# A change to a kernel

A Trainium2 kernel in Tile for eight cores. Each change is traced through the code before it is run; then its result is given, and at the end why.

## The inputs

From the reference program:

~~~python
kernel_name = 'mk_seq_postln_d1_jaxref_r8_5fa99a'
~~~

The reference program's inputs, by name, type and shape, before any split over the cores:

~~~text
L0_attn_x: bfloat16 [8, 512, 128]
L0_attn_W_in: bfloat16 [512, 128]
L0_attn_conv_w: bfloat16 [256, 1, 4]
L0_attn_conv_b: bfloat16 [256]
L0_attn_W_xproj: bfloat16 [33, 256]
L0_attn_W_dt: bfloat16 [256, 1]
L0_attn_b_dt: bfloat16 [256]
L0_attn_A_log: bfloat16 [256, 16]
L0_attn_D: bfloat16 [256]
L0_attn_W_out: bfloat16 [128, 256]
L0_ffn_Wr: bfloat16 [128, 8]
L0_ffn_W1: bfloat16 [8, 128, 512]
L0_ffn_W2: bfloat16 [8, 512, 128]
~~~

## The kernel

This version passes the check below.

~~~python
import random
import concourse.bass as bass
from concourse import mybir
BF = mybir.dt.bfloat16
F32 = mybir.dt.float32
U32 = mybir.dt.uint32
Op = mybir.AluOpType
AF = mybir.ActivationFunctionType
P = 128
T = 512
NS = 16
NT = 4
EPS = 1e-5
LAT = 200.0
LAT_SAME = 127.0
WARM = 19
UNM = (False, False, False, True)
DN = (2, 3)
DGT = 36000.0
FILL = (1, 20, 0, 0)
HC_V = {3, 10, 17, 24, 27, 31}
X1_S = (True, True, True, False)
ROUTE = (False, True, False, False)
SEED = 41519
ORDER = [0, 4, 8, 12, 16, 1, 20, 24, 28, 2, 5, 9, 13, 17, 6, 21, 10, 25, 29, 14, 18, 22, 26, 30, 3, 7, 11, 15, 19, 23, 27, 31]
EXPS = [(0, 0, 1), (1, 0, 1), (2, 0, 1), (3, 0, 1), (4, 0, 1), (0, 1, 4), (5, 0, 1), (6, 0, 1), (7, 0, 1), (2, 1, 3), (1, 1, 4), (3, 1, 4), (4, 1, 4), (2, 3, 4), (5, 1, 4), (6, 1, 4), (7, 1, 4)]
A0_POS = 2
NOISE = 500.0
I0_S = (False, True, True, False)
RES_S = (True, True, False, False)
BPOW = 0.0
EPI = (10000.0, 4000.0, 21000.0, 26000.0)
def input_shard_spec():
    return {"L0_attn_x": (("core_a", "core_b", "hbm"), None, None)}
class Graph:
    def __init__(self, pools, free):
        self.tasks, self.pools, self.free, self.bias = [], pools, dict(free), 0.0
    def add(self, eng, dur, emit, deps=(), after=(), alloc=None, frees=None, ready=0.0, bias=0.0):
        self.tasks.append(dict(eng=eng, dur=dur, emit=emit, deps=[d for d in deps if d is not None],
                               after=[d for d in after if d is not None], alloc=alloc,
                               frees=list(frees or ()), ready=ready, bias=bias + self.bias))
        return len(self.tasks) - 1
    def order(self):
        ts = self.tasks
        n = len(ts)
        succ = [[] for _ in range(n)]
        for i, t in enumerate(ts):
            for d in t["deps"]:
                succ[d].append((i, LAT_SAME if ts[d]["eng"] == t["eng"] else LAT))
            for d in t["after"]:
                succ[d].append((i, 0))
        level = [0.0] * n
        deg = [len(x) for x in succ]
        stack = [i for i in range(n) if not deg[i]]
        while stack:
            i = stack.pop()
            for d in ts[i]["deps"] + ts[i]["after"]:
                deg[d] -= 1
                if not deg[d]:
                    stack.append(d)
            level[i] = ts[i]["dur"] + max([lat + level[j] for j, lat in succ[i]], default=0)
        rng = random.Random(SEED)
        prio = [level[i] + ts[i]["bias"] + rng.uniform(-NOISE, NOISE) for i in range(n)]
        left = [len(t["deps"]) + len(t["after"]) for t in ts]
        rdy = [t["ready"] for t in ts]
        avail = {i for i in range(n) if not left[i]}
        slots = {p: [0.0] * k for p, k in self.pools.items()}
        start = [None] * n
        line = {"hc": [i for i in range(n) if ts[i]["alloc"] == "hc"]}
        while avail:
            best = None
            for i in avail:
                t = ts[i]
                r = max(rdy[i], self.free[t["eng"]])
                if t["alloc"]:
                    if not slots[t["alloc"]] or (t["alloc"] in line and line[t["alloc"]][0] != i):
                        continue
                    r = max(r, min(slots[t["alloc"]]))
                if best is None or r < best:
                    best = r
            pick = None
            for i in avail:
                t = ts[i]
                r = max(rdy[i], self.free[t["eng"]])
                if t["alloc"]:
                    if not slots[t["alloc"]] or (t["alloc"] in line and line[t["alloc"]][0] != i):
                        continue
                    r = max(r, min(slots[t["alloc"]]))
                if r <= best and (pick is None or (prio[i], -i) > (prio[pick], -pick)):
                    pick = i
            t = ts[pick]
            avail.discard(pick)
            if t["alloc"]:
                slots[t["alloc"]].remove(min(slots[t["alloc"]]))
            start[pick] = best
            if t["alloc"] in line:
                line[t["alloc"]].pop(0)
            end = best + t["dur"]
            self.free[t["eng"]] = end
            for p in t["frees"]:
                slots[p].append(end + LAT)
            for j, lat in succ[pick]:
                rdy[j] = max(rdy[j], end + lat)
                left[j] -= 1
                if not left[j]:
                    avail.add(j)
        assert all(x is not None for x in start)
        self.start = start
        return sorted(range(n), key=lambda i: (start[i], i))
    def emit(self):
        for i in self.order():
            self.tasks[i]["emit"]()
def kernel(tc, ins, outs):
    nc = tc.nc
    V, S, G, PE, SP = nc.vector, nc.scalar, nc.gpsimd, nc.tensor, nc.sync
    x_in = ins["L0_attn_x"]
    out = outs[0]
    with tc.sbuf_pool(name="const", bufs=1) as cp, tc.sbuf_pool(name="work", bufs=2) as wp, \
            tc.tile_pool(name="dram", bufs=1, space=bass.MemoryType.DRAM) as dp, \
            tc.psum_pool(name="psd", bufs=3) as psd, tc.psum_pool(name="psy", bufs=1) as psy, \
            tc.psum_pool(name="psg", bufs=3) as psg, tc.manual_schedule():
        def gps(name="g"):
            return psg.tile([P, 512], F32, name=name, tag="g")
        def dps(name="d"):
            return psd.tile([P, 512], F32, name=name, tag="db")
        alog = cp.tile([P, 2, NS], BF, name="alog")
        S.dma_start(out=alog[:], in_=ins["L0_attn_A_log"].rearrange("(p h) s -> p h s", h=2))
        x_tok = wp.tile([P, NT, P], BF, name="x_tok", tag="dm")
        SP.dma_start(out=x_tok[:], in_=x_in[0].rearrange("(p n) m -> p n m", n=NT))
        w_in = wp.tile([P, 2, 2, P], BF, name="w_in", tag="dm")
        SP.dma_start(out=w_in[:], in_=ins["L0_attn_W_in"].rearrange("(z p h) m -> p z h m", z=2, h=2))
        cw = cp.tile([P, 2, 4], BF, name="cw")
        SP.dma_start(out=cw[:], in_=ins["L0_attn_conv_w"].rearrange("(p h) o k -> p h (o k)", h=2))
        wx = cp.tile([33, 2 * P], BF, name="wx")
        SP.dma_start(out=wx[:], in_=ins["L0_attn_W_xproj"][:, :])
        cbias = cp.tile([P, 2], BF, name="cbias")
        SP.dma_start(out=cbias[:], in_=ins["L0_attn_conv_b"].rearrange("(p h) -> p h", h=2))
        wdp = cp.tile([P, 2], BF, name="wdp")
        SP.dma_start(out=wdp[:], in_=ins["L0_attn_W_dt"].rearrange("(p h) o -> p (h o)", h=2))
        bdt = cp.tile([P, 2], BF, name="bdt")
        SP.dma_start(out=bdt[:], in_=ins["L0_attn_b_dt"].rearrange("(p h) -> p h", h=2))
        wo = cp.tile([P, 2 * P], BF, name="wo")
        SP.dma_start(out=wo[:], in_=ins["L0_attn_W_out"][:, :])
        dpar = cp.tile([P, 2], BF, name="dpar")
        SP.dma_start(out=dpar[:], in_=ins["L0_attn_D"].rearrange("(p h) -> p h", h=2))
        wr = cp.tile([P, 8], BF, name="wr")
        SP.dma_start(out=wr[:], in_=ins["L0_ffn_Wr"][:, :])
        diagB = cp.tile([P, NT, NS, P], BF, name="diagB")
        W = NS * P
        zd = [dp.tile([P * (W + 1)], BF, name=f"zd{n}") for n in DN]
        ones = cp.tile([P, P], BF, name="ones")
        V.memset(ones[:], 1.0)
        ident = cp.tile([P, P], BF, name="ident")
        G.affine_select(out=ident[:], in_=ones[:], compare_op=Op.is_equal, fill=0.0, base=0,
                        pattern=[[-1, P]], channel_multiplier=1)
        avg = cp.tile([P, P], BF, name="avg")
        V.memset(avg[:], 1.0 / P)
        avgh = cp.tile([P, P], BF, name="avgh")
        G.memset(avgh[:], 0.5 / P)
        half = cp.tile([P, 1], F32, name="half")
        V.memset(half[:], 0.5)
        iota8 = cp.tile([P, 8], F32, name="iota8")
        G.iota(iota8[:], pattern=[[1, 8]], base=0, channel_multiplier=0, allow_small_or_imprecise_dtypes=True)
        mhalf = cp.tile([P, 1], F32, name="mhalf")
        V.memset(mhalf[:], -0.5)
        xT = cp.tile([P, 3 + T], BF, name="xT")
        V.memset(xT[:, 0:3], 0.0)
        at = {}
        for g in range(4):
            for h in range(2):
                at[h, g] = cp.tile([P, NT, 4, P], F32, name=f"a{h}{g}")
                V.memset(at[h, g][:].rearrange("p n s t -> p (n s) t")[:, :, 0:1], 0.0)
        nA = cp.tile([P, 2, NS], F32, name="nA")
        if DN:
            V.memset(diagB[:, 3], 0.0)
        for z in zd:
            SP.dma_start(out=z[:P * W].rearrange("(t x) -> t x", x=W), in_=diagB[:, 3].rearrange("p s t -> p (s t)"))
        S.activation(nA[:], alog[:], AF.Exp)
        warm = dps("warm")
        for _ in range(WARM):
            PE.matmul(warm[:, :P], ones[:], ones[:], start=True, stop=True)
        ps_x = gps("ps_xT")
        for n in range(NT):
            PE.matmul(ps_x[:].rearrange("p (t n) -> p n t", n=NT)[:, n, :], x_tok[:, n, :], ident[:],
                      start=True, stop=True)
        wz = cp.tile([P, 2, P], BF, name="wz")
        ps_w = gps("ps_wz")
        for h in range(2):
            PE.matmul(ps_w[:, h * P:(h + 1) * P], w_in[:, 1, h, :], ident[:], start=True, stop=True)
        tiny = cp.tile([P, 1], F32, name="tiny")
        S.activation(tiny[:], mhalf[:], AF.Silu)
        dk = wp.tile([P, 2, 4, P], BF, name="dk", tag="xm")
        wc = cp.tile([P, 2, 4, P], BF, name="wc")
        pw = [gps("ps_wc0"), dps("ps_wc1")]
        G.affine_select(out=dk[:, 1, 0:3], in_=cw[:, 1, 0:3].unsqueeze(2).broadcast_to([P, 3, P]),
                        compare_op=Op.is_equal, fill=0.0, base=0, pattern=[[0, 3], [-1, P]], channel_multiplier=1)
        G.affine_select(out=dk[:, 0], in_=cw[:, 0, :].unsqueeze(2).broadcast_to([P, 4, P]),
                        compare_op=Op.is_equal, fill=0.0, base=0, pattern=[[0, 4], [-1, P]], channel_multiplier=1)
        V.tensor_scalar(dk[:, 1, 3], ident[:], cw[:, 1, 3:4], None, Op.mult)
        V.tensor_copy(xT[:, 3:], ps_x[:])
        V.tensor_copy(wz[:], ps_w[:, :256].rearrange("p (h d) -> p h d", h=2))
        pz = [gps("ps_z0"), gps("ps_z1")]
        def mm_wc(h, k):
            PE.matmul(pw[h][:, k * P:(k + 1) * P], w_in[:, 0, h, :], dk[:, h, k, :], start=True, stop=True)
        for k in range(4):
            mm_wc(1, k)
        for k in range(2):
            mm_wc(0, k)
        for h in range(2):
            PE.matmul(pz[h][:], wz[:, h, :], xT[:, 3:], start=True, stop=True)
        for k in range(2, 4):
            mm_wc(0, k)
        S.copy(wc[:, 1], pw[1][:].rearrange("p (k d) -> p k d", k=4))
        V.tensor_copy(wc[:, 0], pw[0][:].rearrange("p (k d) -> p k d", k=4))
        xc = cp.tile([P, 2, T], BF, name="xc")
        sz = cp.tile([P, 2, T], BF, name="sz")
        pc = [gps("ps_cv0"), dps("ps_cv1")]
        for h in (1, 0):
            for k in range(4):
                PE.matmul(pc[h][:], wc[:, h, k, :], xT[:, k:k + T], start=(k == 0), stop=(k == 3))
        S.activation(sz[:, 0, :], pz[0][:], AF.Silu)
        S.activation(sz[:, 1, :], pz[1][:], AF.Silu)
        for h in (1, 0):
            S.activation(xc[:, h, :], pc[h][:], AF.Silu, bias=cbias[:, h:h + 1])
        V.tensor_scalar(nA[:], nA[:], -1.0, None, Op.mult)
        ps_wx = dps("ps_wx")
        wxv = wx[:].rearrange("j (d h) -> j h d", h=2)
        for h in range(2):
            PE.matmul(ps_wx[:, h * 33:(h + 1) * 33], wxv[:, h, :], ident[:33, :33], start=True, stop=True)
        wxT = cp.tile([P, 2, 33], BF, name="wxT")
        wdt = cp.tile([P, 2, P], BF, name="wdt")
        wdf = cp.tile([P, 2], F32, name="wdf")
        V.tensor_copy(wdf[:], wdp[:])
        dD = cp.tile([P, 2, P], BF, name="dD")
        idr = cp.tile([P, P + 8], BF, name="idr")
        woT = cp.tile([P, 2, P + 8], BF, name="woT")
        V.tensor_tensor(idr[:, :P], ident[:], avg[:], Op.subtract)
        for h in range(2):
            V.tensor_scalar(dD[:, h, :], ident[:], dpar[:, h:h + 1], None, Op.mult)
        V.tensor_copy(wxT[:], ps_wx[:, :66].rearrange("p (h d) -> p h d", h=2))
        V.tensor_copy(wdt[:], wxT[:, :, 0:1].broadcast_to([P, 2, P]))
        ps_wo = dps("ps_wo")
        wov = wo[:].rearrange("m (d h) -> m h d", h=2)
        PE.matmul(ps_wo[:, 272:280], avgh[:], wr[:], start=True, stop=True)
        ps_dt = gps("ps_dt")
        PE.matmul(ps_dt[:], wdt[:, 1, :], xc[:, 1, :], start=True, stop=False)
        PE.matmul(ps_dt[:], wdt[:, 0, :], xc[:, 0, :], start=False, stop=True)
        bt = cp.tile([P, NT, NS], BF, name="bt")
        ps_bt = dps("ps_bt")
        for n in range(NT):
            for h in range(2):
                PE.matmul(ps_bt[:, n * NS:(n + 1) * NS], xc[:, h, n * P:(n + 1) * P], wxT[:, h, 1:17],
                          start=(h == 0), stop=(h == 1))
        V.tensor_copy(bt[:], ps_bt[:, :64].rearrange("p (n s) -> p n s", n=NT))
        ct = cp.tile([NS, T], BF, name="ct")
        ps_ct = dps("ps_ct")
        for h in range(2):
            PE.matmul(ps_ct[:NS, :], wxT[:, h, 17:33], xc[:, h, :], start=(h == 0), stop=(h == 1))
        V.scalar_tensor_tensor(idr[:, P:], wr[:], 0.5, ps_wo[:, 272:280], Op.mult, Op.subtract)
        V.tensor_copy(ct[:], ps_ct[:NS, :])
        for h in range(2):
            PE.matmul(ps_wo[:, h * 136:(h + 1) * 136], wov[:, h, :], idr[:], start=True, stop=True)
        for _ in range(8):
            PE.matmul(ps_bt[:, 256:384], ones[:], ones[:], start=True, stop=True)
        c_d = dp.tile([NT, NS, P], BF, name="c_d")
        SP.dma_start(out=c_d[:].rearrange("n s t -> s n t"), in_=ct[:].rearrange("s (n t) -> s n t", n=NT))
        cb = []
        for n in range(NT):
            c = cp.tile([P, NS, P], BF, name=f"cb{n}")
            SP.dma_start(out=c[:], in_=c_d[n].unsqueeze(0).broadcast_to([P, NS, P]))
            cb.append(c)
            if n == 1:
                for k, z in enumerate(zd):
                    SP.dma_start(out=z[:].rearrange("(t x) -> t x", x=W + 1)[:, :W].rearrange(
                        "t (s u) -> t s u", u=P)[:, :, 0], in_=bt[:, DN[k]])
            if n in DN:
                SP.dma_start(out=diagB[:, n].rearrange("p s t -> p (s t)"),
                             in_=zd[DN.index(n)][:P * W].rearrange("(t x) -> t x", x=W))
        w1 = cp.tile([P, 8, 512], BF, name="w1")
        SP.dma_start(out=w1[:], in_=ins["L0_ffn_W1"].rearrange("e d h -> d e h"))
        w2 = cp.tile([P, 8, 4, P], BF, name="w2")
        SP.dma_start(out=w2[:], in_=ins["L0_ffn_W2"].rearrange("e (p c) d -> p e c d", c=4))
        delta = [gps("delta0"), gps("delta1")]
        d0 = cp.tile([P, 2, NT], F32, name="d0")
        dx = cp.tile([P, 2, T], BF, name="dx")
        dxT = cp.tile([P, NT, 2, P], BF, name="dxT")
        for h in range(2):
            S.activation(delta[h][:], ps_dt[:], AF.Softplus, bias=bdt[:, h:h + 1], scale=wdf[:, h:h + 1])
        for h in range(2):
            V.tensor_tensor(dx[:, h], delta[h][:], xc[:, h], Op.mult)
            V.tensor_copy(d0[:, h], delta[h][:].rearrange("p (n t) -> p n t", n=NT)[:, :, 0])
        V.tensor_copy(woT[:], ps_wo[:, :272].rearrange("p (h d) -> p h d", h=2))
        def diag_b(n, g):
            s0, s1 = 4 * g, 4 * g + 4
            G.affine_select(out=diagB[:, n, s0:s1], in_=bt[:, n, s0:s1].unsqueeze(2).broadcast_to([P, 4, P]),
                            compare_op=Op.is_equal, fill=0.0, base=0,
                            pattern=[[0, 4], [-1, P]], channel_multiplier=1)
        a0 = cp.tile([P, NT, 8, 4], F32, name="a0")
        res = [cp.tile([P, P], BF, name=f"res{n}") for n in range(NT)]
        every = [cp.tile([P, 8, P], BF, name=f"every{n}") for n in range(NT - 1)]
        every.append(cp.tile([P // 2, 8, 2, P], BF, name="every3"))
        chs = [None] + [cp.tile([P, 8, 4], BF, name=f"ch{n}") for n in range(1, NT)]
        y02 = psy.tile([P, 2, 2, P], F32, name="y02", tag="y02")
        y13 = psy.tile([P, 2, 2, P], F32, name="y13", tag="y13")
        ys = [y02[:, 0], y13[:, 0], y02[:, 1], y02[:, 0]]
        pys = [y13[:, 1, n % 2, :] for n in range(NT)]
        hts, dbs, hcs, dxps = {}, {}, {}, {}
        st8 = [dict() for _ in range(NT)]
        order = [(b // 4, b % 4) for b in ORDER]
        pos = {b: i for i, b in enumerate(order)}
        gr = Graph(dict(g=1, db=3, hc=6), dict(V=20400.0, S=20498.0, G=17900.0, PE=18500.0, SP=0.0, E0=0.0, E1=0.0, E2=0.0, E3=0.0))
        DX, AZ = 20100.0, 20100.0
        def small(d, key, cols=1, dt=F32):
            t = d[key] = wp.tile([P, cols], dt, name=key, tag=key, bufs=3 if cols > 8 else 4)
            return t
        def f_dxt(n):
            t0 = n * P
            ps = dxps[n] = (dps if n % 2 else gps)("ps_dxT")
            for h in range(2):
                PE.matmul(ps[:, h * P:(h + 1) * P], dx[:, h, t0:t0 + P], ident[:], start=True, stop=True)
        def f_dxc(n):
            V.tensor_copy(dxT[:, n], dxps[n][:, :256].rearrange("p (h d) -> p h d", h=2))
        def f_a0(h):
            G.tensor_tensor(a0[:].rearrange("p n (g h) s -> p n h g s", h=2)[:, :, h],
                            d0[:, h].unsqueeze(2).unsqueeze(3).broadcast_to([P, NT, 4, 4]),
                            nA[:, h, :].rearrange("p (g s) -> p g s", g=4).unsqueeze(1).broadcast_to([P, NT, 4, 4]), Op.mult)
        def f_exps(q, lo, hi, s):
            h, g = q % 2, q // 2
            dv = delta[h][:].rearrange("p (n t) -> p n t", n=NT)[:, lo:hi, 1:]
            S.activation(at[h, g][:, lo:hi, s, 1:], dv, AF.Exp, scale=nA[:, h, 4 * g + s:4 * g + s + 1])
        def f_ch(n, lo, hi, eng):
            eng.tensor_tensor(chs[n][:, lo:hi].unsqueeze(3), hts[n - 1][:, lo:hi, :, P - 1:P],
                              a0[:, n, lo:hi].unsqueeze(3), Op.mult)
        def f_db(p, fill):
            q, n = order[p]
            db = dbs[p] = psd.tile([P, 4, P], F32, name="db", tag="db")
            if fill:
                PE.matmul(db[:], ident[:], diagB[:, 0, 0:4, :], start=True, stop=True)
            PE.matmul(db[:], dxT[:, n, q % 2, :], diagB[:, n, 4 * (q // 2):4 * (q // 2) + 4, :],
                      start=True, stop=(n == 0))
        def f_carry(p):
            q, n = order[p]
            PE.matmul(dbs[p][:, :, 0:1], ident[:], chs[n][:, q].unsqueeze(2), start=False, stop=True)
        def f_scan(p):
            q, n = order[p]
            h, g = q % 2, q // 2
            if n not in hts:
                hts[n] = wp.tile([P, 8, 4, P], BF, name=f"ht{n}", tag="ht", bufs=3)
            V.tensor_tensor_scan(hts[n][:, q].rearrange("p s t -> p (s t)"),
                                 at[h, g][:, n].rearrange("p s t -> p (s t)"),
                                 dbs[p][:].rearrange("p s t -> p (s t)"), 0.0, Op.mult, Op.add)
        def f_hc(p, eng):
            q, n = order[p]
            hc = hcs[p] = wp.tile([P, 4, P], BF, name="hc", tag="hc", bufs=6)
            eng.tensor_tensor(hc[:], hts[n][:, q], cb[n][:, 4 * (q // 2):4 * (q // 2) + 4, :], Op.mult)
        def f_sigma(p):
            q, n = order[p]
            h, g = q % 2, q // 2
            if g == 0:
                PE.matmul(ys[n][:, h, :], dD[:, h, :], xc[:, h, n * P:(n + 1) * P],
                          start=(h == 0), stop=False)
            for s in range(4):
                PE.matmul(ys[n][:, h, :], ident[:], hcs[p][:, s, :], start=False, stop=(q == 7 and s == 3))
        def f_yg(n):
            yg = st8[n]["yg"] = wp.tile([P, 2, P], BF, name="yg", tag="yg")
            V.tensor_tensor(yg[:], ys[n], sz[:, :, n * P:(n + 1) * P], Op.mult)
        def f_r1(n):
            r1 = st8[n]["r1"] = gps("r1")
            PE.matmul(r1[:, :136], xT[:, 3 + n * P:3 + (n + 1) * P], idr[:], start=True, stop=False)
            for h in range(2):
                PE.matmul(r1[:, :136], st8[n]["yg"][:, h, :], woT[:, h, :], start=False, stop=(h == 1))
            st8[n]["rt"] = r1
        def f_rt(n):
            rt = small(st8[n], "rt", 136)
            S.copy(rt[:], st8[n]["r1"][:, :136])
        def f_bn(n, src, key):
            V.bn_stats(small(st8[n], key, 6)[:], st8[n][src][:, :P])
        def f_sq(n):
            junk = wp.tile([P, P], BF, name="junk", tag="junk")
            S.activation(junk[:], st8[n]["rt"][:, :P], AF.Square, scale=P ** -0.5, accum_out=small(st8[n], "var")[:])
        def f_max(n):
            V.max(small(st8[n], "m8", 8)[:], st8[n]["rt"][:, P:136])
        def f_idx(n):
            V.max_index(small(st8[n], "i8", 8, U32)[:], st8[n]["m8"][:], st8[n]["rt"][:, P:136])
        def f_aggr(n, key, k):
            V.bn_aggr(small(st8[n], "mv" + k, 2)[:], st8[n][key][:])
        def f_pow(n, k):
            src = st8[n]["var"][:] if k == "a" else st8[n]["mvb"][:, 1:2]
            G.tensor_scalar(small(st8[n], "ve" + k)[:], src, EPS, None, Op.add)
            G.tensor_tensor(small(st8[n], "rs" + k)[:], st8[n]["ve" + k][:], mhalf[:], Op.pow)
        def f_i0(n):
            (S.copy if I0_S[n] and not ROUTE[n] else V.tensor_copy)(small(st8[n], "i0")[:], st8[n]["i8"][:, 0:1])
        def f_oh(n):
            V.tensor_scalar(small(st8[n], "ohf" if UNM[n] else "oh", 8, F32 if UNM[n] else BF)[:], iota8[:],
                            st8[n]["i0"][:], None, Op.is_equal)
            st8[n]["oh"] = st8[n]["ohf" if UNM[n] else "oh"]
        def f_route(n):
            f_max(n)
            f_df(n)
            f_idx(n)
            f_i0(n)
            f_oh(n)
        def f_dm(n):
            dm = st8[n]["dm"] = wp.tile([P, 8, P], BF, name="dm", tag="dm")
            G.affine_select(out=dm[:], in_=st8[n]["oh"][:].unsqueeze(2).broadcast_to([P, 8, P]),
                            compare_op=Op.is_equal, fill=0.0, base=0,
                            pattern=[[0, 8], [-1, P]], channel_multiplier=1)
        def f_nb(n, k):
            V.tensor_scalar(small(st8[n], "nb" + k)[:], st8[n]["mv" + k][:, 0:1], st8[n]["rs" + k][:], -1.0,
                            Op.mult, Op.mult)
        def f_norm(n, src, dst, k, eng):
            d = st8[n]
            if eng == "S":
                S.activation(dst, d[src][:, :P], AF.Identity, bias=d["nb" + k][:], scale=d["rs" + k][:])
            else:
                V.tensor_scalar(dst, d[src][:, :P], d["mv" + k][:, 0:1], d["rs" + k][:], Op.subtract, Op.mult)
        def f_x1(n, eng):
            d = st8[n]
            x1 = d["x1"] = wp.tile([P, P], BF, name="x1", tag="x1", bufs=4)
            if eng == "S":
                S.activation(x1[:], d["rt"][:, :P], AF.Copy, scale=d["rsa"][:])
            else:
                V.tensor_scalar(x1[:], d["rt"][:, :P], d["rsa"][:], None, Op.mult)
        def f_df(n):
            d = st8[n]
            V.tensor_tensor(small(d, "df")[:], d["m8"][:, 0:1], d["m8"][:, 1:2], Op.subtract)
        def f_th(n):
            S.activation(small(st8[n], "th")[:], st8[n]["df"][:], AF.Tanh, scale=st8[n]["rsa"][:])
        def f_wt(n):
            S.activation(small(st8[n], "wt")[:], st8[n]["th"][:], AF.Identity, scale=0.5, bias=half[:])
        def f_px(n, q):
            px = st8[n][f"px{q}"] = gps("px")
            PE.matmul(px[:], st8[n]["x1"][:], st8[n]["dm"][:, 4 * q:4 * q + 4, :], start=True, stop=True)
        def f_xm(n, q):
            d = st8[n]
            if "xm" not in d:
                d["xm"] = wp.tile([P, 8, P], BF, name="xm", tag="xm")
            S.copy(d["xm"][:, 4 * q:4 * q + 4, :], d[f"px{q}"][:].rearrange("p (e t) -> p e t", e=4))
        def f_up(n, e):
            d = st8[n]
            rhs = d["x1T"][:] if UNM[n] else d["xm"][:, e, :]
            ph = d[f"ph{e}"] = gps("ph") if n < 3 else dps("ph")
            for c in range(4):
                PE.matmul(ph[:, c * P:(c + 1) * P], w1[:, e].rearrange("p (j c) -> p c j", c=4)[:, c], rhs,
                          start=True, stop=True)
        def f_gelu(n, e):
            d = st8[n]
            if "ha" not in d:
                d["ha"] = wp.tile([P, 32, P], BF, name="ha", tag="ha")
            S.activation(d["ha"][:, 4 * e:4 * e + 4, :], d[f"ph{e}"][:].rearrange("p (k t) -> p k t", k=4), AF.Gelu)
        def f_down(n, e):
            d = st8[n]
            if UNM[n]:
                d[f"pe{e}"] = gps("pe")
            dst = d[f"pe{e}"][:, :P] if UNM[n] else pys[n]
            for c in range(4):
                PE.matmul(dst, d["ha"][:, 4 * e + c, :], w2[:, e, c, :],
                          start=(c == 0 and (UNM[n] or e == 0)), stop=(c == 3 and (UNM[n] or e == 7)))
        def f_r2(n):
            d = st8[n]
            d["r2"] = wp.tile([P, P], F32, name="r2", tag="r2", bufs=3)
            V.scalar_tensor_tensor(d["r2"][:], pys[n], d["wt"][:], d["x1"][:], Op.mult, Op.add)
        def f_ow(n):
            d = st8[n]
            V.tensor_scalar(small(d, "ow", 8)[:], d["oh"][:], d["wt"][:], None, Op.mult)
        def f_acc(n, e):
            d = st8[n]
            nacc = wp.tile([P, P], F32, name="acc", tag="acc")
            V.scalar_tensor_tensor(nacc[:], d[f"pe{e}"][:, :P], d["ow"][:, e:e + 1],
                                   d["x1"][:] if e == 0 else d["r2"][:], Op.mult, Op.add)
            d["r2"] = nacc
        def f_pt(n):
            pt = st8[n]["pt"] = (gps if n < 3 else dps)("pt")
            PE.matmul(pt[:, :P], st8[n]["x1"][:], ident[:], start=True, stop=True)
        def f_x1T(n):
            t = st8[n]["x1T"] = wp.tile([P, P], BF, name="x1T", tag="x1T")
            V.tensor_copy(t[:], st8[n]["pt"][:, :P])
        def f_send(n):
            if n < 3:
                cc.remote_dma_broadcast_einops(every[n][:], res[n][:], remote_sem=cc.sems[n], repeat="R p f -> S p R f")
            else:
                cc.remote_dma_broadcast_einops(every[n][:], res[n][:].rearrange_multi_partition("(p b) f -> p b f", b=2),
                                               remote_sem=cc.sems[n], repeat="R p b f -> S p R b f")
        def f_store(n):
            cc.wait_inc(cc.sems[n], 16, acquire=[every[n][:]])
            dst = out[:, n * P:(n + 1) * P, :]
            dst = dst.rearrange("r p f -> p r f") if n < 3 else dst.rearrange("r (p b) f -> p r b f", b=2)
            SP.dma_start(out=dst, in_=every[n][:])
        A = gr.add
        def B(f, *a):
            return lambda: f(*a)
        dxc, diag = [], {}
        for n in range(NT):
            i = A("PE", 140, B(f_dxt, n), ready=DX + 200 * n, alloc="db" if n % 2 else "g")
            dxc.append(A("V", 331, B(f_dxc, n), [i], frees=["db" if n % 2 else "g"]))
        for n in range(NT):
            for g in range(4):
                diag[n, g] = None if n in DN else A("G", 579, B(diag_b, n, g))
        az = []
        for h in range(2):
            az.append(A("G", 249, B(f_a0, h), ready=AZ))
        ex = {}
        prev = None
        def exps(q, lo, hi, dur):
            nonlocal prev
            for s in range(4):
                prev = A("S", dur / 4, B(f_exps, q, lo, hi, s), after=[prev])
            for n in range(lo, hi):
                ex[q, n] = prev
        for k, (q, lo, hi) in enumerate(EXPS):
            if k == A0_POS:
                a0x = prev = A("S", 200, lambda: S.activation(a0[:], a0[:], AF.Exp), az, after=[prev])
            exps(q, lo, hi, 4 * (149 + 106 * (hi - lo)))
        gr.tasks[prev]["frees"] += ["g", "g"]
        gl = A("S", 1377, lambda: S.activation(tiny[:], mhalf[:], AF.Gelu), after=[prev])
        scan, hc, sg, chb = {}, {}, {}, {}
        last = {n: max(i for i, b in enumerate(order) if b[1] == n) for n in range(NT)}
        tile_end = {}
        prev_sg = {}
        ps_ = prev_db = None
        for p, (q, n) in enumerate(order):
            fill = FILL[0] <= p < FILL[1] or FILL[2] <= p < FILL[3]
            need = prev_db = A("PE", 266 * (1 + fill), B(f_db, p, fill), [dxc[n], diag[n, q // 2]], after=[prev_db],
                               alloc="db", ready=DGT if n in DN else 0.0)
            if n:
                q4 = q // 4 * 4
                prev4 = [pos[k, n - 1] for k in range(q4, q4 + 4)]
                if n == 1 or max(prev4) > pos[q4, n]:
                    c = A("V", 73, B(f_ch, n, q, q + 1, V), [scan[pos[q, n - 1]], a0x])
                else:
                    if q % 4 == 0:
                        chb[n, q // 4] = A("G", 183, B(f_ch, n, q, q + 4, G), [scan[k] for k in prev4] + [a0x])
                    c = chb[n, q // 4]
                need = A("PE", 10, B(f_carry, p), [c], after=[need])
            scan[p] = ps_ = A("V", 1116, B(f_scan, p), [need, ex[q, n]], after=[ps_], frees=["db"])
            on_v = 4 * q + n in HC_V
            hc[p] = A("V" if on_v else "G", 335 if on_v else 1107, B(f_hc, p, V if on_v else G), [scan[p]],
                      alloc="hc", ready=25000.0, bias=1e5 * on_v)
            aft = [prev_sg.get(n)]
            if q == 0 and n >= 2:
                aft += [sg[last[0]], sg[last[2]] if n == 3 else None]
            sg[p] = prev_sg[n] = A("PE", 264 + (66 if q < 2 else 0), B(f_sigma, p), [hc[p]], after=aft, frees=["hc"])
        prev_dn = sg[last[1]]
        r2 = prev_ge = None
        for n in range(NT):
            gr.bias = EPI[n]
            i = yg = A("V", 335, B(f_yg, n), [sg[last[n]]])
            if n in (0, 2):
                gr.tasks[sg[pos[0, 2 if n == 0 else 3]]]["deps"].append(yg)
            if n == 1:
                gr.tasks[dn0]["deps"].append(yg)
            r1 = A("PE", 210, B(f_r1, n), [i], alloc="g" )
            rt = A("S", 164, B(f_rt, n), [r1], frees=["g"]) if n < 3 else r1
            sq = A("S", 300, B(f_sq, n), [rt])
            pw_ = A("G", 680, B(f_pow, n, "a"), [sq], bias=BPOW)
            if ROUTE[n]:
                oh = df = A("V", 800, B(f_route, n), [rt])
            else:
                mx = A("V", 77, B(f_max, n), [rt])
                df = A("V", 73, B(f_df, n), [mx])
                ix = A("V", 77, B(f_idx, n), [mx])
                i0 = A("S" if I0_S[n] else "V", 94 if I0_S[n] else 69, B(f_i0, n), [ix])
                oh = A("V", 133, B(f_oh, n), [i0])
            if n < 3:
                if not UNM[n]:
                    dm = A("G", 1033, B(f_dm, n), [oh])
                if X1_S[n]:
                    x1 = A("S", 293, B(f_x1, n, "S"), [pw_])
                else:
                    x1 = A("V", 200, B(f_x1, n, "V"), [pw_])
            else:
                x1 = A("V", 260, B(f_x1, n, "V"), [pw_], frees=["g"])
            if UNM[n]:
                pool = "g" if n < 3 else "db"
                pt = A("PE", 66, B(f_pt, n), [x1], after=[prev_db] if n == 3 else [], alloc=pool)
                xt = A("V", 198, B(f_x1T, n), [pt], frees=[pool])
            th = A("S", 187, B(f_th, n), [df, pw_], after=[gl])
            wt = A("S", 187, B(f_wt, n), [th])
            if not UNM[n]:
                xm = []
                for k in range(2):
                    i = A("PE", 266, B(f_px, n, k), [x1, dm], alloc="g")
                    xm.append(A("S", 478, B(f_xm, n, k), [i], frees=["g"], after=[gl]))
            else:
                ow = A("V", 133, B(f_ow, n), [wt, oh])
            acc = None
            for e in range(8):
                up = A("PE", 270, B(f_up, n, e), [xt if UNM[n] else xm[e // 4]], alloc="g" if n < 3 else "db")
                ge = prev_ge = A("S", 478, B(f_gelu, n, e), [up], frees=["g" if n < 3 else "db"], after=[gl, prev_ge])
                if not UNM[n]:
                    prev_dn = A("PE", 270, B(f_down, n, e), [ge, r2 if e == 0 else None], after=[prev_dn])
                    if n == 0 and e == 0:
                        dn0 = prev_dn
                else:
                    dn = A("PE", 270, B(f_down, n, e), [ge], alloc="g")
                    acc = A("V", 263, B(f_acc, n, e), [dn, ow, acc], frees=["g"])
            if not UNM[n]:
                acc = r2 = A("V", 263, B(f_r2, n), [prev_dn, wt, x1])
            i = A("V", 202, B(f_bn, n, "r2", "sr"), [acc])
            i = A("V", 75, B(f_aggr, n, "sr", "b"), [i])
            i = A("G", 680, B(f_pow, n, "b"), [i], bias=BPOW)
            if RES_S[n]:
                i = A("V", 130, B(f_nb, n, "b"), [i])
                i = A("S", 387, lambda n=n: f_norm(n, "r2", res[n][:], "b", "S"), [i])
            else:
                i = A("V", 256, lambda n=n: f_norm(n, "r2", res[n][:], "b", "V"), [i])
            i = A("G", 130, B(f_send, n), [i])
            i = A("SP", 400, B(f_store, n), [i])
            A(f"E{n}", 4700 if n < 3 else 4000, lambda: None, [i])
        with tc.collective(replica_groups=[list(range(8))], shared_outs=[e[:] for e in every], sems=NT) as cc:
            gr.emit()
~~~

## The check

Each version is built for the chip and then run in the instruction-level simulator with its race detector on. The run must end, and the outputs must be finite and agree with the reference within bounds. A version can fail by a data race, a semaphore race, a deadlock, NaN or inf, wrong values, a read of memory that it has not written, or a refusal by the build. The simulator fills memory that was never written with NaN and refuses most reads of bytes that still belong to an earlier tile. Tile gives a tile its slot at its first write; tiles of one tag take their slots in the order in which the code first writes them, while other ready work may be reordered; a deadlock over slots is found when the kernel is built. The race detector takes semaphore waits and drains, with what follows from them, as order. Queue order serves between TensorE's matmuls and transposes, except in the row-tile case below; on another engine it does not order a compute instruction's write after an earlier compute instruction's read, whatever the distance. It also counts as data races, when nothing orders them, two engines on one PSUM bank and 32-partition quadrant, reads included; two matmuls from different row tiles of one tiling mode into one bank and quadrant; and two Pool instructions in which different Q7 cores both read or both write the same 16 partitions, the cores being counted from each operand's start partition. A wait on an engine's compute instruction covers its earlier compute instructions. Most reads of SBUF or PSUM bytes last written under another tensor's name are refused, padding included.

## Change 1, to the kernel above

~~~diff
--- before.py
+++ after.py
@@ -14,22 +14,22 @@
 LAT = 200.0
 LAT_SAME = 127.0
 WARM = 19
-UNM = (False, False, False, True)
+UNM = (False, False, True, True)
 DN = (2, 3)
-DGT = 36000.0
+DGT = {2: 32300.0, 3: 35400.0}
 FILL = (1, 20, 0, 0)
-HC_V = {3, 10, 17, 24, 27, 31}
-X1_S = (True, True, True, False)
-ROUTE = (False, True, False, False)
-SEED = 41519
-ORDER = [0, 4, 8, 12, 16, 1, 20, 24, 28, 2, 5, 9, 13, 17, 6, 21, 10, 25, 29, 14, 18, 22, 26, 30, 3, 7, 11, 15, 19, 23, 27, 31]
-EXPS = [(0, 0, 1), (1, 0, 1), (2, 0, 1), (3, 0, 1), (4, 0, 1), (0, 1, 4), (5, 0, 1), (6, 0, 1), (7, 0, 1), (2, 1, 3), (1, 1, 4), (3, 1, 4), (4, 1, 4), (2, 3, 4), (5, 1, 4), (6, 1, 4), (7, 1, 4)]
-A0_POS = 2
+HC_V = {3, 8, 15, 25, 29, 31}
+X1_S = (True, False, False, False)
+ROUTE = (False, False, False, False)
+SEED = 962539
+ORDER = [0, 4, 8, 12, 16, 1, 5, 20, 24, 9, 28, 13, 17, 2, 6, 21, 25, 10, 29, 14, 18, 22, 26, 30, 3, 7, 11, 15, 19, 23, 27, 31]
+EXPS = [(0, 0, 1), (1, 0, 2), (2, 0, 1), (3, 0, 1), (4, 0, 1), (0, 1, 4), (6, 0, 1), (5, 0, 1), (7, 0, 1), (2, 1, 3), (3, 1, 4), (4, 1, 4), (1, 2, 4), (5, 1, 4), (6, 1, 4), (7, 1, 2), (7, 2, 4), (2, 3, 4)]
+A0_POS = 3
 NOISE = 500.0
 I0_S = (False, True, True, False)
-RES_S = (True, True, False, False)
-BPOW = 0.0
-EPI = (10000.0, 4000.0, 21000.0, 26000.0)
+RES_S = (False, True, True, False)
+BPOW = 10000.0
+EPI = (9000.0, 6000.0, 37000.0, 87000.0)
 def input_shard_spec():
     return {"L0_attn_x": (("core_a", "core_b", "hbm"), None, None)}
 class Graph:
@@ -521,7 +521,7 @@
         for p, (q, n) in enumerate(order):
             fill = FILL[0] <= p < FILL[1] or FILL[2] <= p < FILL[3]
             need = prev_db = A("PE", 266 * (1 + fill), B(f_db, p, fill), [dxc[n], diag[n, q // 2]], after=[prev_db],
-                               alloc="db", ready=DGT if n in DN else 0.0)
+                               alloc="db", ready=DGT[n] if n in DN else 0.0)
             if n:
                 q4 = q // 4 * 4
                 prev4 = [pos[k, n - 1] for k in range(q4, q4 + 4)]
~~~

### Trace

1. The diff by hunk.
 - `UNM` sets tile 2 to the unmasked path. This touches `pt`, `x1T`, `ohf`, `ow`, `pe` (tag "g"), `acc` (2 slots) and the bank `y13`.
 - `DGT` becomes a dict per tile.
 - `HC_V`, `X1_S`, `ROUTE` and `RES_S` move work between Vector, Scalar and GpSimd.
 - `SEED`, `ORDER`, `EXPS`, `A0_POS`, `BPOW` and `EPI` alter the emitted order.
 - The last hunk reads `DGT[n] if n in DN`.

2. `DGT[n]`: `DN = (2, 3)` and the dict keys are 2 and 3. It is a list-scheduler ready time, not a synchronisation. The `diagB[:, n]` DMA write against the matmul read stays an access dependency. Closed.

3. `ORDER` has 32 entries. Positions: 0:0, 1:4, 2:8, 3:12, 4:16, 5:1, 6:5, 7:20, 8:24, 9:9, 10:28, 11:13, 12:17, 13:2, 14:6, 15:21, 16:25, 17:10, 18:29, 19:14, 20:18, 21:22, 22:26, 23:30, then 3, 7, 11, 15, 19, 23, 27, 31.
 Is every tile in ascending q, as `start=(h == 0)` under `g == 0` needs? n=1 gives 1,5,9,13,17,21,25,29; the other tiles also ascend. `prev_sg` holds sigma to that order, so q=0 clears the bits first.

4. Carries: n=1 takes single `f_ch`; 5 comes after 4, 21 after 20, 29 after 28. For n=2, q 0..3, the previous positions are 5, 6, 9, 11, all below pos 13, so one GpSimd group. For q 4..7 they are 12, 15, 16, 18, below 20: a group again. For n=3 the previous positions for q 0..3 are 13, 14, 17, 19, below 24; for q 4..7 they are 20..23, below 28. No `scan[...]` key is looked up early.

5. `EXPS` coverage by q:
 - q0: 0-1, 1-4; q1: 0-2, 2-4; q2: 0-1, 1-3, 3-4.
 - q3 to q6: 0-1, 1-4; q7: 0-1, 1-2, 2-4.
 All 32 `ex` keys exist, each column is written once, and `t=0` comes from the memset. The last entry is now (2,3,4); `prev` points to it and it frees both delta slots after every delta reader. `A0_POS = 3` still puts `a0x` in the chain, and each carry depends on `a0x`.

6. y02 and y13. `ys[2]` starts after `sg[last[0]]` and `yg(0)`; `ys[3]` starts after the sigmas of 0 and 2 and `yg(2)`. As the Trainium skill's PSUM page puts it, a `first_mm` clears the bits of the whole bank over its quadrants, so these edges matter, and they remain. Tile 2 no longer writes `pys[2]`; `prev_dn` runs through tiles 0 and 1 only. `dn(1,0)` keeps its `r2` edge, so `pys[1]` cannot clear a live `pys[0]`.

7. Tile 2 names. `n < 3` keeps `rt` in SBUF, and x1 on Vector reads `d["rt"]` and `d["rsa"]`. `f_pt` uses `gps` and its pool string is "g": consistent. `f_oh` writes `ohf`, then `st8[n]["oh"]`, and `f_ow` depends on `oh`. `f_acc` at e=0 reads `x1`, later `d["r2"]`; `f_bn` and `f_norm` read `d["r2"]` at emission, after the eighth acc. `f_nb` precedes the Scalar norm. `dm` and `xm` are not read for n=2. The operands match those of tile 3's forms, and GpSimd still gets no PSUM operand.

8. `ROUTE` all False: tile 1 takes separate max, df, idx, i0, oh, with edges from mx to both df and ix. `I0_S[1]` is True, so `S.copy` converts U32 to F32, with a matching "S" task. Closed. With `RES_S[0]` False, tile 0 normalises on Vector from `mvb` and `rsb`, both written earlier.

9. Question: can the scheduler starve on "g"? Up and down of tile 2 now share three slots. `up(2,0..2)` may hold all three, and `ge(2,0)` waits through `prev_ge` for `ge(1,7)`, whose up also needs "g". That would leave `order` with `pick` None at `t = ts[pick]` if tile 2's `xt` came before tile 1's last ups were issued, since bias 37000 beats 6000.
 Rough times: exps total about 24.3 us from 20.5, so gelus begin near 46. Tile 1's last scan is position 18 and tile 2's is 23, five scans and about 6 us later. Tile 1's ups fall near 55 to 59, and tile 2's `xt` near 60 or later, after yg, r1, rt, sq, pow, x1 and pt. Narrow but ordered by this estimate.

10. Can downs taken out of order fill "g"? Neighbouring acc levels differ by 263 + 127 = 390, and the noise differs by at most 1000. `dn(2,k+3)` is 1170 lower, so it cannot overtake `dn(2,k)` on priority; at most two downs overtake it. Tile 3's `r1` holds a slot only until `x1`. Likely closed for a single chain.

11. Question: the `acc` tag has two slots and is not in `Graph`. Each chain holds the old acc while writing the new one. If `acc(3,1)` were emitted before the last reader of `acc(2,7)` (the Scalar norm of tile 2), the build would find a cycle. With tile 3 alone this could not occur.

12. Order of the two chains. `prev_ge` forces all eight tile-2 gelus before tile 3's. Tile 3's ups need `xt(3)`, which follows the last scan by hc, sigma, yg, r1, sq, pow, x1, pt: about 5 us, with the first acc about 6 us after that scan. Tile 2 ends its scans eight scans (over 9 us) earlier.
 Its accs have bias 37000 and go ahead of scans when ready; if alternated with scans they may run to about the last scan, leaving few after it. The tail bn, aggr, pow, nb, norm takes about 2.5 us with latencies. The norm must also start before `ge(3,*)` saturates Scalar, since bias 87000 wins there. The estimate leaves roughly 2 to 3 us. The exact emitted order depends on `random.Random(962539)` and cannot be drawn by hand.

13. Other slots: `rt` has 3 buffers for 3 writers; `x1` has 4; `x1T` has 2 for 2 writers; `ha` has 2, where tile 2 waits for tile 0's downs and tile 3 for tile 1's, both far earlier. `ht` has 3: `hts[3]` at position 24 needs the hc of tile 0, last at position 10, and the `f_ch` of tile 1, last at position 18. `hc` keeps its line of 6. No new SBUF tag appears, so space does not grow.

14. HC_V, positions: 8 at 2, 3 at 24, 15 at 27, 25 at 16, 29 at 18, 31 at 31. `alloc="hc"` with `line` keeps slot order, and a Vector hc becomes eligible only as head. No cycle.

15. Weighing. Data order, coverage, bank flags and operands close. The riskiest new access is the acc pair of tiles 2 and 3; `after=[gl, prev_ge]` together with the scan distance puts tile 2's norm ahead by estimate, not by an edge. Second is "g" shared by up and down. Either would appear when the kernel is built, the first as a deadlock, the second as an error in `order`. The forecast is a pass, with deadlock as the main alternative.

Verdict before the run: it passes the check (chance of passing: 72 in 100).

### Result

The version deadlocked.

~~~text
concourse.bass_interp.DeadlockException: Deadlock detected!
Tile acc_1292 (needed by I-1293, InstTensorScalarPtr from kernel.py::469) is waiting for a slot of tag 'acc' (without tag= or offset=, a tile's tag is its name) of pool 'work' (bufs=2); all of that tag's slots are held by acc_1261, acc_1269.
Tile pe_1319 (needed by I-1320, InstMatmult from kernel.py::457) is waiting for a slot of tag 'g' of pool 'psg' (bufs=3); all of that tag's slots are held by pe_1279, pe_1286, pe_1303.
If the tiles on a line above must be live at the same time, raise bufs= for their tag or give some of them another tag.
Core 0, ins I-1309, InstTensorScalarPtr from kernel.py::469 deadlocked waiting for instruction I-1293, InstTensorScalarPtr from kernel.py::469 to complete in instruction I-1309
Core 0, ins I-1317, InstTensorScalarPtr from kernel.py::469 deadlocked waiting for instruction I-1309, InstTensorScalarPtr from kernel.py::469 to complete in instruction I-1317
Core 0, ins I-1321, InstMatmult from kernel.py::457 deadlocked waiting for instruction I-1320, InstMatmult from kernel.py::457 to start in instruction I-1321
Core 0, ins I-1322, InstMatmult from kernel.py::457 deadlocked waiting for instruction I-1321, InstMatmult from kernel.py::457 to start in instruction I-1322
Core 0, ins I-1326, InstTensorScalarPtr from kernel.py::409 deadlocked waiting for instruction I-1317, InstTensorScalarPtr from kernel.py::469 to start in instruction I-1326
Core 0, ins I-1328, InstMatmult from kernel.py::444 deadlocked waiting for instruction I-1323, InstMatmult from kernel.py::457 to start in instruction I-1328
Core 0, ins I-1329, InstMatmult from kernel.py::444 deadlocked waiting for instruction I-1328, InstMatmult from kernel.py::444 to start in instruction I-1329
Core 0, ins I-1330, InstMatmult from kernel.py::444 deadlocked waiting for instruction I-1329, InstMatmult from kernel.py::444 to start in instruction I-1330
Core 0, ins I-1330, InstMatmult from kernel.py::444 deadlocked waiting for
~~~

## Trying a fix

Step 11 found it: acc_1261 and acc_1269 fill tag `acc`, so acc_1293 stalls I-1309 and I-1317; I-1326, likely tile 2's `f_nb`, queues behind them, and its norm would free a slot. pe_1319 is a consequence. Two heads plus one new accumulator need three buffers.

~~~diff
--- before.py
+++ after.py
@@ -466,5 +466,5 @@
         def f_acc(n, e):
             d = st8[n]
-            nacc = wp.tile([P, P], F32, name="acc", tag="acc")
+            nacc = wp.tile([P, P], F32, name="acc", tag="acc", bufs=3)
             V.scalar_tensor_tensor(nacc[:], d[f"pe{e}"][:, :P], d["ow"][:, e:e + 1],
                                    d["x1"][:] if e == 0 else d["r2"][:], Op.mult, Op.add)
~~~

Each chain's older accumulator has its last reader already emitted, so at most two heads and the new tile are live, whatever the interleaving. The `g` slots then drain as `Graph` planned. The extra slot takes 512 bytes per partition; a count of the printed tiles gives roughly 204 KiB of 208 KiB. The remaining risk is another tag outside `Graph`, such as `ha`, or a later fault hidden by this deadlock; neither looks likely. Chance of passing: 88 in 100.

The patched version passed the check.

The run confirms that a third `acc` slot removes the deadlock and that no second fault lay behind it for the check; the patched version was not run on a chip. It does not test which tile each name belongs to, or the space total. The try misnames the waiting tile: the message gives it as acc_1292, needed by instruction I-1293, and no tile acc_1293 is reported. The patch cures the fault with the whole change kept. It adds no order and gives up no overlap, only 512 bytes per partition.

## Why change 1 failed

By the check's rule, tiles of one tag are first written in the order in which the code writes them. `Graph` counts slots for "g", "db" and "hc" but not for "acc", so the order it emits may ask for a slot whose release it has placed later. Before the change tile 3 alone was unmasked. Each `f_acc` then read one accumulator while writing the next, and two slots were enough.

On a chip. The build stops while the instructions are being ordered, so no program exists and nothing reaches a chip.

The trace in hindsight. Step 11 posed the right question, though its condition is too wide: `f_norm` is on Scalar, so an acc emitted before it but after `f_nb` need not close a cycle. Step 12 answered with an estimate from scan distance, and its margin of 2 to 3 us did not hold; step 15 repeated it when it put tile 2's norm ahead and forecast a pass. The accs follow the gelus, which `after=[gl, prev_ge]` merely chains with no gap.

If the gelus run back to back at 478 each, tile 3's second acc comes about 956 after tile 2's last. `f_nb` comes at least 263+127+202+127+75+200+680+200 = 1874 after that last acc starts, so it is emitted later on Vector. No edge forbids this, and the bias of 87000 favours tile 3. The printed durations showed the risk without drawing the random order.

Step 9's starvation did not occur: instructions were emitted, so `order` had finished and its assertion held. Step 10's closing "for a single chain" left the two-chain case open. The patched version needs no timing estimate for `acc`, because three slots hold both heads and the new tile in any interleaving.

To carry over. When a change lets a second chain use a tag that the kernel's own scheduler does not track, count the slots with the first chain's last tile still held for its final reader. Demand a slot for it, or an edge before the second chain's next write, not a timing estimate.
